# A change to a kernel

A Trainium2 kernel in raw Bass. Each change is traced through the code before it is run; then its result is given, and at the end why.

## The inputs

From the reference program:

~~~python
kernel_name = 'mk_adaln_attn_ffn_d1_seqx_r8_28af5c'
~~~

The reference program's inputs, by name, type and shape:

~~~text
x: float32 [16, 128, 128]
cond_1024: float32 [16, 128]
L0_cond_gate_w: float32 [384, 4]
L0_cond_gate_b: float32 [4]
L0_cond_time_w: float32 [128, 8]
L0_cond_time_b: float32 [8]
L0_cond_ew1: float32 [4, 128, 512]
L0_cond_eb1: float32 [4, 512]
L0_cond_ew2: float32 [4, 512, 128]
L0_cond_eb2: float32 [4, 128]
L0_cond_sw1: float32 [128, 512]
L0_cond_sb1: float32 [512]
L0_cond_sw2: float32 [512, 128]
L0_cond_sb2: float32 [128]
L0_attn_in_proj_w: float32 [772, 128]
L0_attn_conv_w: float32 [512, 4]
L0_attn_conv_b: float32 [512]
L0_attn_dt_bias: float32 [4]
L0_attn_A_log: float32 [4]
L0_attn_D: float32 [4]
L0_attn_norm_w: float32 [256]
L0_attn_out_proj_w: float32 [128, 256]
L0_cond2_weight_matrix: float32 [256, 128]
L0_cond2_W_proj: float32 [128, 128]
L0_cond2_b_proj: float32 [128]
L0_ffn_w1: float32 [512, 128]
L0_ffn_b1: float32 [512]
L0_ffn_w2: float32 [128, 512]
L0_ffn_b2: float32 [128]
~~~

## The kernel

This version passes the check below. Parts that the changes do not touch are left out, as marked.

~~~python
import concourse.bass as bass
from concourse import mybir
from contextlib import ExitStack
import math
class Order:
    def __init__(self, eng, sem):
        self.eng, self.sem, self.count = eng, sem, 0
    def step(self, ins):
        self.count += 1
        ins.then_inc(self.sem, 1)
        return self.count
    def wait(self, mark=None):
        self.eng.wait_ge(self.sem, self.count if mark is None else mark)
    def link(self, ins):
        self.step(ins)
        self.wait()
def build(nc, x, cond, gate_w, gate_b, time_w, time_b, ew1, eb1, ew2, eb2, sw1, sb1, sw2, sb2,
# ... lines 18 to 24 left out
    AX = mybir.AxisListType
    P = 128
    B, L, DM = x.shape
# ... lines 28 to 30 left out
    DI = out_w.shape[1]
    JI = DI // P
    NH = dt_bias.shape[0]
    HD = DI // NH
    CD = conv_w.shape[0]
    JC = CD // P
    KW = conv_w.shape[1]
    F = f_w1.shape[0]
    FC = F // P
    GB = 4
    NG = B // GB
    GT = GB * L
    GP = GB // 2
    L3 = L // 3
    EPS = 1e-5
# ... lines 46 to 48 left out
    GR = GB * NH
    XS, WS, CS, IS = 8.0, 1024.0, 8.0, 64.0
    XC = JI
    ctx = ExitStack()
    with ctx:
        def sb(name, shape, dt=f32):
            return ctx.enter_context(nc.sbuf_tensor(name, shape, dt))
        def sem(name):
            return ctx.enter_context(nc.semaphore(name))
        bank = [ctx.enter_context(nc.psum_tensor(f"bank{i}", [P, 512], f32)) for i in range(8)]
# ... lines 59 to 154 left out
        dt_all = sb("dt_all", [P, B, NH])
        dA_all = sb("dA_all", [P, GR])
# ... lines 157 to 162 left out
        x_dt = sb("x_dt", [P, GB, DI])
# ... lines 164 to 166 left out
        y_ms = sb("y_ms", [P, GB])
# ... lines 168 to 180 left out
        wmean = sb("wmean", [P, 2])
        wscale = sb("wscale", [P, 2])
        ssq = sb("ssq", [P, 2, 2, GB])
        amax = sb("amax", [P, 2, 2, GB])
        ms = sb("ms", [P, 2, 2, GB])
        rr = sb("rr", [P, 2, 2, GB])
        cl = sb("cl", [P, 2, 2, GB])
        inv = sb("inv", [P, 2, 2, GB])
# ... lines 189 to 195 stand in the diff
        q1 = sb("q1", [P, GT], bf16)
        q1_T = sb("q1_T", [P, GT], bf16)
        h_sq = sb("h_sq", [P, F])
        q2 = sb("q2", [P, GB, F], bf16)
        q2_T = sb("q2_T", [P, GB, F], bf16)
        y_out = sb("y_out", [P, GB, DM])
        names = """proj_in shared_in experts_in down_s_in downs_in bias_in in_in ffn_in gate_in mix_in rows_in
            dA_out dA_in out_sent v_order p_order ident_ready idle_ready consts
# ... lines 204 to 207 left out
            c_T_psum c_hi_ready c_lo_ready dt_psum dt_in dt_exp dt_w dt_ln dt_mul dA_ready dA_T_psum dA_row_ready dA_psum D_diag_ready
            in_psum in_hi_ready in_ready in_tap_ready out_ready
# ... lines 210 to 217 stand in the diff
        ROWS = 5
        LAST = NG - 1
        def col(c, n=1):
            return cols[:, c:c + n]
        IN_PARTS = ((slice(0, X0), bank[7][:, 0:X0]), (slice(X0, TAP0), bank[6][:, DI:2 * DI]),
                    (slice(TAP0, TAP0 + 2 * BC), bank[4][:, :]), (slice(TAP0 + 2 * BC, TAP0 + 4 * BC), bank[5][:, :]))
        def grp(t, g):
            return t[:, g * GB:(g + 1) * GB, :].rearrange("p b d -> p (b d)")
        def ffn_bank(g, b):
# ... lines 227 to 232 stand in the diff
            return bank[c % 2] if g else bank[(0, 1, 2, 0)[c]]
        def done(g, p=None):
            return g + 1 if p is None else LAST + 1 + p
        def batches(p=None):
            return range(GB) if p is None else range(2 * p, 2 * p + 2)
        def span(p=None):
            return slice(0, GB) if p is None else slice(2 * p, 2 * p + 2)
        def over(p=None, n=DM):
            return slice(0, GB * n) if p is None else slice(2 * p * n, (2 * p + 2) * n)
# ... lines 242 to 245 left out
        def _(sp):
# ... lines 247 to 256 left out
            for lo in (0, 32, 64):
                for dst, src in ((b2_rows[lo:lo + E, :], eb2),
                                 (b2_rows[lo + E:lo + E + 1, :], sb2.rearrange("(c p) -> c p", p=P))):
                    sp.dma_start(dst, src).then_inc(s["bias_in"], 16)
            for dst, src in ((in_nat[:, :, :], in_w[0:6 * P, :].rearrange("(c p) d -> p c d", p=P)),
# ... lines 262 to 267 left out
                sp.dma_start(dst, src).then_inc(s["in_in"], 16)
            for dst, src in ((w1_nat[:, :, :], f_w1.rearrange("(c p) d -> p c d", p=P)), (w2_nat[:, :], f_w2),
                             (b1_sb[:, :], f_b1.partition_broadcast(P)), (b2_sb[:, :], f_b2.partition_broadcast(P))):
                sp.dma_start(dst, src).then_inc(s["ffn_in"], 16)
            sp.dma_start(proj_sb[:, :], proj_w).then_inc(s["proj_in"], 16)
            def spread_decays(g):
# ... lines 274 to 276 left out
                if g:
                    sp.wait_ge(s["scan_done"], g * GB)
                sp.dma_start(dA_bc[:, :, :].rearrange("p b n -> p (b n)"),
                             dA_dram[g, :].partition_broadcast(P)).then_inc(s["dA_in"], 16)
            def send(g, p=None):
# ... lines 282 to 288 stand in the diff
                    send(g - 2)
            send(LAST - 2)
            send(LAST - 1)
            for p in range(GP):
                send(LAST, p)
            sp.wait_ge(s["out_sent"], 16 * (LAST + GP))
        @block.gpsimd
        def _(pool):
# ... lines 297 to 312 left out
            order.wait()
# ... lines 314 to 321 left out
            order.wait()
# ... lines 323 to 325 left out
            order.wait()
            pool.sem_inc(s["consts"], 1)
            order.step(pool.tensor_copy(identb[:, :], ident[:, :]))
            order.wait()
# ... lines 330 to 333 left out
            order.wait()
# ... lines 335 to 342 left out
            def residual(g):
                pool.wait_ge(s["y_added"], (g + 1) * GB)
                pool.wait_ge(s["dA_ready"], g + 1)
# ... lines 346 to 359 left out
            def times_D(g):
                pool.wait_ge(s["x_ready"], (g + 1) * XC)
                if g:
                    pool.wait_ge(s["y_g_ready"], g * GP)
# ... lines 364 to 368 left out
            def norm_power(g, p=None):
                pool.wait_ge(s["ms_ready"], done(g, p))
                pool.tensor_tensor(y_r[:, span(p)], y_ms[:, span(p)], minus_half[:, span(p)], ALU.pow)\
                    .then_inc(s["yr_ready"], 1)
            def add_b2(g):
                pool.wait_ge(s["r_grp_ready"], (g + 1) * GB)
                pool.tensor_tensor(res[:, g * GB:(g + 1) * GB, :], r_grp[:, :, :],
                                   b2_sb[:, :].unsqueeze(1).broadcast_to([P, GB, DM]), ALU.add)\
                    .then_inc(s["res_b2_ready"], 1)
            def quant_power(g, k, p=None):
                pool.wait_ge(s[f"ssq{k + 1}"], g * GB + batches(p).stop)
                order.link(pool.tensor_scalar(ms[:, g % 2, k, span(p)], ssq[:, g % 2, k, span(p)], EPS * (DM, F)[k], None,
# ... lines 381 to 386 stand in the diff
            order.link(pool.tensor_copy(b2_first[64:NR, :], b2_rows[64:NR, :]))
            order.link(pool.tensor_tensor(b2_parts[64:NR, :], b2_rows[64:NR, :], b2_first[64:NR, :], ALU.subtract))
# ... lines 389 to 392 left out
            for k in range(KW):
# ... lines 394 to 411 left out
            f, m = LAST - 1, LAST
            norm_power(m, 0)
# ... lines 414 to 419 stand in the diff
            quant_power(m, 1, 1)
        @block.scalar
        def _(act):
# ... lines 423 to 425 left out
            for src, c in small:
                act.dma_start(rows[c:c + src.shape[0], :], src).then_inc(s["rows_in"], 16)
            assert len(small) == ROWS
            for dst, src in ((time_w_sb[:, :], time_w),
# ... lines 430 to 432 left out
                act.dma_start(dst, src).then_inc(s["gate_in"], 16)
# ... lines 434 to 456 left out
            def shared_gelu(g, c):
# ... lines 458 to 460 left out
                act.activation(hid_s[:, g % 2, c, :], shared_bank(g, c)[:, :], ACT.Gelu_apprx_tanh, bias=col(C_SB1 + c),
                               scale=1.0 / (XS * WS)).then_inc(s["gelu_s_done"], 1)
            def slot_gelu(g, u):
# ... lines 464 to 467 left out
                for c in range(HC):
                    at = slice(c * L, (c + 1) * L)
                    ins = act.activation(hid[:, u % 4, at], bank[u % 2][:, at], ACT.Gelu_apprx_tanh,
                                         bias=slot_bias[:, b, k, c:c + 1], scale=1.0 / (XS * WS))
                ins.then_inc(s["gelu_done"], 1)
            def copy_shared(g):
                act.wait_ge(s["down_s_done"], g + 1)
                if g:
                    act.wait_ge(s["c_T_psum"], g * GP)
                    act.wait_ge(s["res_ready"], g)
                act.copy(c_grp[:, :, :].rearrange("p b d -> p (b d)"), bank[3][:, :]).then_inc(s["y_s_copied"], 1)
            def first_parts(g, p):
                act.wait_ge(s["c_T_psum"], g * GP + p + 1)
                act.activation(c_hi[:, g * GT + 2 * p * L:g * GT + (2 * p + 2) * L], bank[2 + p][:, 0:2 * L], ACT.Copy,
                               scale=CS).then_inc(s["c_hi_ready"], 1)
            def in_first(n):
                at, src = IN_PARTS[n]
                act.wait_ge(s["in_psum"], n + 1)
                act.activation(in_hi[:, at], src, ACT.Copy, scale=IS).then_inc(s["in_hi_ready"], 1)
# ... lines 487 to 505 left out
            def decay_exp(g):
                act.wait_ge(s["dt_mul"], g + 1)
                act.activation(dA_all[:, :], dt_t[0][:, :], ACT.Exp, scale=-1.0).then_inc(s["dt_exp"], 1)
            def last_tap(g, j):
                act.wait_ge(s["xr_psum"], g * XC + j + 1)
                if g:
                    act.wait_ge(s["xs_T_psum"], g * GP)
# ... lines 513 to 515 left out
            def silu_x(g, j):
                act.wait_ge(s["x_conv_ready"], g * XC + j + 1)
                act.activation(xbc[:, j, :], xbc[:, j, :], ACT.Silu, bias=col(C_CB + j),
                               scale=1.0 / (CS * IS)).then_inc(s["x_ready"], 1)
            def silu_bc(g, n):
# ... lines 521 to 523 left out
                act.activation(xbc[:, JI + n, :], bank[n][:, :], ACT.Silu, bias=col(C_CB + JI + n),
                               scale=1.0 / (CS * IS)).then_inc(s["bc_ready"], 1)
            def silu_z(g, j):
                act.wait_ge(s["z_psum"], g * JI + j + 1)
                if g:
                    act.wait_ge(s["y_g_ready"], g * GP)
                act.activation(z_act[:, j, :], bank[j][:, :], ACT.Silu, scale=1.0 / (CS * IS)).then_inc(s["z_ready"], 1)
# ... lines 531 to 535 left out
            def squares(g, p):
                act.wait_ge(s["y_g_ready"], g * GP + p + 1)
                if g:
                    act.wait_ge(s["ss_psum"], g)
                act.activation(y_sq[:, :, pair_cols(p)], y_g[:, :, pair_cols(p)], ACT.Square).then_inc(s["y_sq_ready"], 1)
            def copy_r_T(g, p=None):
                act.wait_ge(s["rT_psum"], done(g, p))
                if g:
                    act.wait_ge(s["e_psum"], g)
                src = bank[5][:, :] if p is None else bank[2 + p][:, 0:2 * L]
                act.copy(r_T[:, over(p, L)], src).then_inc(s["rT_ready"], 1)
            def copy_e(g, p=None):
                act.wait_ge(s["e_psum"], done(g, p))
                if g:
                    act.wait_ge(s["q1_ready"], g)
                src = bank[4][:, :] if p is None else bank[4 + p][:, 0:2 * DM]
                act.copy(e_grp[:, span(p), :].rearrange("p b d -> p (b d)"), src).then_inc(s["e_ready"], 1)
            def squares_1(g, p=None):
                act.wait_ge(s["e_ready"], done(g, p))
                for b in batches(p):
                    act.activation(e_sq[:, b * DM:(b + 1) * DM], e_grp[:, b, :], ACT.Square,
                                   accum_out=ssq[:, g % 2, 0, b:b + 1])\
                        .then_inc(s["ssq1"], 1)
            def copy_q1_T(g, p=None):
                act.wait_ge(s["q1T_psum"], done(g, p))
                if g:
                    act.wait_ge(s["h_psum"], g * GB)
                if p is None:
                    act.copy(q1_T[:, :], bank[7][:, 0:GT // 2].bitcast(bf16)).then_inc(s["q1T_ready"], 1)
                else:
                    act.activation(q1_T[:, over(p, L)], bank[p][:, 0:2 * L], ACT.Copy, bias=-MAGIC)\
                        .then_inc(s["q1T_ready"], 1)
            def gelu(g, b):
                act.wait_ge(s["h_pre_ready"], g * GB + b + 1)
                act.activation(h_of(g)[:, b, :], h_of(g)[:, b, :], ACT.Gelu).then_inc(s["h_act_ready"], 1)
            def squares_2(g, b):
                act.wait_ge(s["h_act_ready"], g * GB + b + 1)
                if g + b:
                    act.wait_ge(s["ssq2"], g * GB + b)
                act.activation(h_sq[:, :], h_of(g)[:, b, :], ACT.Square,
                               accum_out=ssq[:, g % 2, 1, b:b + 1]).then_inc(s["ssq2"], 1)
            def copy_q2_T(g, b):
                act.wait_ge(s["q2T_psum"], g * GB + b + 1)
# ... lines 579 to 584 stand in the diff
            for c in range(HC):
                shared_gelu(0, c)
# ... lines 587 to 607 left out
            for g in range(NG):
# ... lines 609 to 648 left out
                copy_r_T(g)
# ... lines 650 to 655 left out
                first_parts(e, 1)
                if e < LAST:
# ... lines 658 to 676 stand in the diff
            squares_2(f, 2)
            copy_q1_T(m, 1)
            squares_2(f, 3)
            for p in range(GP):
                for b in batches(p):
                    gelu(m, b)
                for b in batches(p):
# ... lines 684 to 690 stand in the diff
            order = Order(dve, s["v_order"])
            v, link = nc.vector, order.link
# ... lines 693 to 715 left out
            v.memset(q2_T[:, 0, :], 0.0).then_inc(s["idle_ready"], 1)
# ... lines 717 to 724 left out
            order.wait()
# ... lines 726 to 739 left out
            v.tensor_reduce(gmax[:, :], gl[:, :], AX.X, ALU.max, negate=True).then_inc(s["gl_ready"], 1)
# ... lines 741 to 759 left out
            order.wait()
# ... lines 761 to 784 left out
            order.wait()
# ... lines 786 to 790 left out
            order.wait()
# ... lines 792 to 799 left out
            def add_slots(g, p):
                dve.wait_ge(s["y_s_copied"], g + 1)
                dve.wait_ge(s["down_done"], g * U + 4 * p + 4)
                order.wait(w_slot_at)
                at = bank[2 + p][:, :].rearrange("q (b k d) -> q b k d", k=K, d=DM)
                first = []
                for k in range(K):
                    for b in range(2):
                        if k:
                            order.wait(first[b])
# ... lines 810 to 816 left out
            def second_parts(g, p):
                dve.wait_ge(s["c_hi_ready"], g * GP + p + 1)
# ... lines 819 to 822 left out
            def in_second(n):
                at, src = IN_PARTS[n]
# ... lines 825 to 827 left out
            def out_weights():
# ... lines 829 to 831 left out
                for h in range(NH):
                    lo = h % 2 * HD
                    order.step(v.tensor_copy(D_col[lo:lo + HD, h // 2:h // 2 + 1], D_all[lo:lo + HD, h:h + 1]))
                order.wait()
                dve.sem_inc(s["out_ready"], 1)
            def weight_means():
# ... lines 838 to 844 stand in the diff
                link(v.tensor_copy(uw[:, :], bank[6][0:B, 0:P]))
                exact_parts(uw[:, :], uw_rest, uw_parts, B)
                for k in range(3):
                    order.step(v.tensor_copy(uw_rows[32 * k:32 * k + B, :], uw_parts[:, k, :]))
                order.wait()
                dve.sem_inc(s["uw_ready"], 1)
            def steps(g):
                return dt_all[:, g * GB:(g + 1) * GB, :].rearrange("p b h -> p (b h)")
# ... lines 853 to 863 left out
            def step_sums(g):
                dve.wait_ge(s["dt_exp"], 2 * g + 2)
                v.tensor_scalar(dt_t[2][:, :], dt_t[1][:, :], 1.0, None, ALU.add).then_inc(s["dt_w"], 1)
# ... lines 867 to 869 left out
            def step_decays(g):
# ... lines 871 to 874 left out
                v.tensor_tensor(dt_t[0][:, :].rearrange("p (b h) -> p b h", h=NH), dt_all[:, g * GB:(g + 1) * GB, :],
                                A_pos[:, :].unsqueeze(1).broadcast_to([P, GB, NH]), ALU.mult).then_inc(s["dt_mul"], 1)
            def decay_starts(g):
                dve.wait_ge(s["dt_exp"], 2 * g + 3)
                v.memset(dA_all[0:1, :], 0.0).then_inc(s["dA_ready"], 1)
# ... lines 880 to 884 left out
            def conv_x(g, k):
                back = KW - 1 - k
                for j in range(XC):
                    if k == KW - 2:
                        dve.wait_ge(s["x_tap_ready"], g * XC + j + 1)
                    else:
                        order.wait(tap_at[j])
                    acc = xbc[:, j, :].rearrange("p (b t) -> p b t", t=L)[:, :, back:]
                    raw = bank[4 + j][:, :].rearrange("p (b t) -> p b t", t=L)[:, :, 0:L - back]
                    ins = v.scalar_tensor_tensor(out=acc, in0=raw, scalar=conv_w_sb[:, j, k:k + 1], in1=acc,
                                                 op0=ALU.mult, op1=ALU.add)
                    if k:
                        tap_at[j] = order.step(ins)
                    else:
                        ins.then_inc(s["x_conv_ready"], 1)
            tap_at = {}
            def x_times_dt(g, p):
                dve.wait_ge(s["xs_T_psum"], g * GP + p + 1)
                if g:
                    dve.wait_ge(s["y_psum"], g * GB)
                dtb = dt_all[:, g * GB + 2 * p:g * GB + 2 * p + 2, :].rearrange("p b h -> p (b h)")
                v.tensor_tensor(x_dt[:, 2 * p:2 * p + 2, :].rearrange("p b (h q) -> p (b h) q", q=HD),
                                bank[5 - p][:, :].rearrange("p (m q) -> p m q", q=HD),
                                dtb.unsqueeze(2).broadcast_to([P, 2 * NH, HD]),
                                ALU.mult).then_inc(s["x_dt_ready"], 1)
            def scan(g, b):
                if b == 0:
                    dve.wait_ge(s["consts"], 2)
                    if g:
# ... lines 914 to 920 stand in the diff
                v.tensor_tensor_scan(out=mixer[:, b, :], data0=decays,
                                     data1=ident4[:, :, :].rearrange("p h t -> p (h t)"), initial=0.0,
                                     op0=ALU.mult, op1=ALU.add).then_inc(s["scan_done"], 1)
            def mix(g, b):
                dve.wait_ge(s["scan_done"], g * GB + b + 1)
                dve.wait_ge(s["g_copied"], g + 1)
                v.tensor_tensor(mixer[:, b, :].rearrange("p (h t) -> p h t", t=L),
                                mixer[:, b, :].rearrange("p (h t) -> p h t", t=L),
                                g_sb[:, b * L:(b + 1) * L].unsqueeze(1).broadcast_to([P, NH, L]),
                                ALU.mult).then_inc(s["mix_ready"], 1)
            def gate_y(g, p):
                dve.wait_ge(s["z_ready"], (g + 1) * JI)
                dve.wait_ge(s["y_psum"], g * GB + 2 * p + 2)
                if g:
                    dve.wait_ge(s["out_proj_psum"], g)
                    dve.wait_ge(s["y_sq_ready"], g * GP)
                at = pair_cols(p)
                y = bank[4 + p][:, :].rearrange("q (j n) -> q j n", j=JI)
                if g < LAST:
                    dve.wait_ge(s["xD_ready"], g + 1)
                    link(v.tensor_tensor(y_g[:, :, at], y, xD[:, :, at], ALU.add))
                    y = y_g[:, :, at]
                v.tensor_tensor(y_g[:, :, at], y, z_act[:, :, at], ALU.mult).then_inc(s["y_g_ready"], 1)
            def sum_halves(g, p):
# ... lines 945 to 954 stand in the diff
                dve.wait_ge(s["res_ready"], g + 1)
                if g:
                    dve.wait_ge(s["rT_psum"], g)
                    dve.wait_ge(s["res_b2_ready"], g)
                for b in batches(p):
                    src = bank[4][:, b * DM:(b + 1) * DM] if p is None else bank[p][:, b % 2 * DM:(b % 2 + 1) * DM]
# ... lines 961 to 974 stand in the diff
                at = span(p)
                dve.wait_ge(s[f"rr{k + 1}"], done(g, p))
                order.wait(inv_at[g, k, p])
# ... lines 978 to 990 stand in the diff
                    ins = v.tensor_scalar(q1_f[:, b * DM:(b + 1) * DM], e_grp[:, b, :],
                                          qm[:, g % 2, 0, b:b + 1], MAGIC, ALU.mult, ALU.add)
                    if not as_f32(g, 0):
                        order.step(ins)
                if not as_f32(g, 0):
                    order.wait()
                    if g:
                        dve.wait_ge(s["q1T_psum"], g)
                    ins = v.tensor_scalar(q1[:, over(p)], q1_f[:, over(p)], MAGIC, None, ALU.subtract)
# ... lines 1000 to 1014 stand in the diff
                    .then_inc(s["q2_f_ready"], 1)
            def whole_2(g, b):
                dve.wait_ge(s["q2_f_ready"], g * GB + b + 1)
                if g:
                    dve.wait_ge(s["q2T_psum"], g * GB)
                v.tensor_scalar(q2[:, b, :], h_of(g)[:, b, :], MAGIC, None, ALU.subtract).then_inc(s["q2_ready"], 1)
            def copy_q2_T(g, b):
                dve.wait_ge(s["q2T_psum"], g * GB + b + 1)
                if g:
                    dve.wait_ge(s["o_psum"], g)
                if as_f32(g, 1):
                    v.tensor_scalar(q2_T[:, b, :], ffn_bank(g, b)[:, :], MAGIC, None, ALU.subtract)\
                        .then_inc(s["q2T_ready"], 1)
                else:
# ... lines 1029 to 1040 stand in the diff
            in_second(0)
            in_second(1)
            out_weights()
# ... lines 1044 to 1050 left out
            for g in range(NG):
# ... lines 1052 to 1054 left out
                    scales_in(f, 0)
                step_sums(g)
                step_decays(g)
# ... lines 1058 to 1065 stand in the diff
                decay_rows(g)
                conv_x(g, 1)
                conv_x(g, 0)
                if f >= 0:
                    for b in range(GB):
                        scale_h(f, b)
                scan(g, 0)
                scan(g, 1)
                x_times_dt(g, 0)
# ... lines 1075 to 1101 left out
                mean_square(g)
                if f >= 0:
                    round_2(f, 2)
                    round_2(f, 3)
                    whole_2(f, 2)
# ... lines 1107 to 1113 stand in the diff
                if f >= 0:
                    copy_q2_T(f, 2)
                    copy_q2_T(f, 3)
                largest_1(g)
                inverses(g, 0)
                add_slots(e, 1)
                second_parts(e, 1)
# ... lines 1121 to 1165 stand in the diff
            for p in range(GP):
# ... lines 1167 to 1182 stand in the diff
        def _(pe):
            mm, tr = pe.matmul, pe.transpose
            def keep_busy(n, w, moving):
                for _ in range(n):
                    mm(bank[0][:, :], w, moving, start=True, stop=True)
            idle = q2_T[:, 0, 0:P], q2_T[:, 0, :]
# ... lines 1189 to 1288 left out
            def project_dt(g):
                pe.wait_ge(s["in_ready"], 1)
                pe.wait_ge(s["c_lo_ready"], g * GP + 2)
                w = slice(DI, DI + NH)
                for b in range(GB):
                    at = slice(g * GT + b * L, g * GT + (b + 1) * L)
# ... lines 1295 to 1307 stand in the diff
                pe.wait_ge(s["dA_ready"], g + 1)
                tr(bank[3][0:GR, 128:128 + L], dA_all[:, :], ident[:, :]).then_inc(s["dA_T_psum"], 1)
            def x_proj(g, j):
                if g:
                    pe.wait_ge(s["rT_ready"], g)
                    pe.wait_ge(s["e_ready"], g)
                pe.wait_ge(s["in_ready"], len(IN_PARTS))
                w, at = slice(X0 + j * P, X0 + (j + 1) * P), slice(g * GT, (g + 1) * GT)
                three(bank[4 + j][:, :], in_hi[:, w], in_lo[:, w], c_hi[:, at], c_lo[:, at]).then_inc(s["xr_psum"], 1)
            def conv_proj(g, n, taps):
                if taps[0] == 0:
                    if g < LAST:
                        pe.wait_ge(s["gelu_s_done"], (g + 1) * HC + 3 + n)
                    else:
                        pe.wait_ge(s["gelu_done"], g * U + U - 1 + n)
                dst = bank[n][:, :].rearrange("p (b t) -> p b t", t=L)
                hi = c_hi[:, g * GT:(g + 1) * GT].rearrange("p (b t) -> p b t", t=L)
                lo = c_lo[:, g * GT:(g + 1) * GT].rearrange("p (b t) -> p b t", t=L)
                for k in taps:
                    w0 = TAP0 + (KW - 1 - k) * BC + n * P
                    w = slice(w0, w0 + P)
                    to, of = slice(k, L), slice(0, L - k)
                    mm(dst[:, :, to], in_hi[:, w], hi[:, :, of], start=(k == 0), stop=False)
                    mm(dst[:, :, to], in_hi[:, w], lo[:, :, of], start=False, stop=False)
                    ins = mm(dst[:, :, to], in_lo[:, w], hi[:, :, of], start=False, stop=(k == KW - 1))
                if taps[-1] == KW - 1:
                    ins.then_inc(s["bc_psum"], 1)
# ... lines 1335 to 1338 left out
            def transpose_x(g, p):
                pe.wait_ge(s["x_ready"], (g + 1) * XC)
                for b in range(2):
                    for j in range(JI):
                        ins = tr(bank[5 - p][:, (b * JI + j) * P:(b * JI + j + 1) * P],
                                 xbc[:, j, (2 * p + b) * L:(2 * p + b + 1) * L], ident[:, :])
                ins.then_inc(s["xs_T_psum"], 1)
            def c_dot_b(g):
# ... lines 1347 to 1349 left out
                else:
                    pe.wait_ge(s["c_lo_ready"], g * GP + 1)
# ... lines 1352 to 1355 left out
            def heads(g, b):
                p = b // 2
                pe.wait_ge(s["x_dt_ready"], g * GP + 2)
                if g == LAST and b % 2 == 0:
                    pe.wait_ge(s["D_diag_ready"], JI)
                    for j in range(JI):
                        mm(bank[4 + p][:, j * 2 * L:(j + 1) * 2 * L], D_diag[:, j, :], xbc[:, j, pair_cols(p)],
                           start=(j == 0), stop=False)
                pe.wait_ge(s["mix_ready"], g * GB + b + 1)
                for h in range(NH):
                    lo = h % 2 * HD
                    at = (h // 2 * 2 + b % 2) * L
                    ins = mm(bank[4 + p][lo:lo + HD, at:at + L], x_dt[:, b, h * HD:(h + 1) * HD],
                             mixer[:, b, h * L:(h + 1) * L], start=(g < LAST),
                             stop=(g < LAST or b % 2 == 1 and h >= NH - 2))
                ins.then_inc(s["y_psum"], 1)
            def out_proj(g, p):
                pe.wait_ge(s["y_g_ready"], g * GP + p + 1)
# ... lines 1374 to 1381 left out
            def sum_squares(g, p=None):
                if p is None:
                    pe.wait_ge(s["y_g_ready"], (g + 1) * GP)
                    pe.wait_ge(s["y_sum_ready"], (g + 1) * GP)
# ... lines 1386 to 1388 left out
                else:
                    pe.wait_ge(s["y_sq_ready"], g * GP + p + 1)
# ... lines 1391 to 1394 left out
                ins.then_inc(s["ss_psum"], 1)
            def transpose_r(g, p=None):
                pe.wait_ge(s["r_grp_ready"], g * GB + batches(p).stop)
                if p is None:
                    pe.wait_ge(s["ms_ready"], g + 1)
# ... lines 1400 to 1402 left out
                ins.then_inc(s["rT_psum"], 1)
            def mix_condition(g, p=None):
# ... lines 1405 to 1407 left out
                else:
                    pe.wait_ge(s["y_g_ready"], g * GP + p + 1)
# ... lines 1410 to 1415 left out
            def mix_product(g, p=None):
                to = bank[4][:, :] if p is None else bank[4 + p][:, 0:2 * P]
                pe.wait_ge(s["rT_ready"], done(g, p))
# ... lines 1419 to 1421 left out
                ins.then_inc(s["e_psum"], 1)
            def transpose_q1(g, p=None):
                pe.wait_ge(s["q1_ready"], done(g, p))
                if p is not None:
                    pe.wait_ge(s["r_grp_ready"], g * GB + batches(p).stop)
                elif g:
                    pe.wait_ge(s["y_out_ready"], g)
# ... lines 1429 to 1436 left out
                ins.then_inc(s["q1T_psum"], 1)
            def ffn_up(g, b):
                pe.wait_ge(s["q1T_ready"], done(g, b // 2 if g == LAST else None))
                if g == LAST:
                    pe.wait_ge(s["e_ready"], done(g, b // 2))
                else:
                    if b >= 2:
# ... lines 1444 to 1449 stand in the diff
                pe.wait_ge(s["q2_f_ready" if as_f32(g, 1) else "q2_ready"], g * GB + b + 1)
                if g == LAST or b < 2:
                    pe.wait_ge(s["h_pre_ready"], (g + 1) * GB)
                else:
                    pe.wait_ge(s["q2T_ready"], g * GB + b - 1)
                for c in range(FC):
                    if as_f32(g, 1):
                        ins = tr(ffn_bank(g, b)[:, c * L:(c + 1) * L], h_of(g)[:, b, c * P:(c + 1) * P], ident[:, :])
                    else:
                        ins = tr(ffn_bank(g, b)[:, c * L // 2:(c + 1) * L // 2].bitcast(bf16),
                                 q2[:, b, c * P:(c + 1) * P], identb[:, :])
                ins.then_inc(s["q2T_psum"], 1)
# ... lines 1462 to 1474 stand in the diff
            pe.wait_ge(s["up_lo_ready"], 1)
            for c in range(3):
                shared_up(0, c)
            pe.wait_ge(s["spread_ready"], 1)
            mm(bank[3][:, 0:B * (K * E + K)], ones[0:B, :], spread[:, :, :].rearrange("k b e -> k (b e)"),
# ... lines 1480 to 1504 left out
            tr(bank[7][:, DI:DI + NH], in_nat_dt[:, :], ident[0:NH, 0:NH]).then_inc(s["in_psum"], 1)
# ... lines 1506 to 1528 left out
            mm(bank[7][:, 0:2], ones[:, :], wsum[:, :], start=True, stop=True).then_inc(s["sum_psum"], 1)
# ... lines 1530 to 1541 left out
            for g in range(NG):
# ... lines 1543 to 1554 left out
                else:
                    pe.wait_ge(s["out_ready"], 1)
                    pe.wait_ge(s["proj_in"], 16)
                    mm(bank[6][:, 0:B], proj_sb[:, :], col(C_COND, B), start=True, stop=True).then_inc(s["u_psum"], 1)
# ... lines 1559 to 1575 left out
                if f < 0:
                    pe.wait_ge(s["u_ready"], 1)
                    pe.wait_ge(s["mix_in"], 16)
                    mm(bank[6][0:B, 0:P], u_T[:, :], mix_sb[:, 0, :], start=True, stop=True).then_inc(s["uw_psum"], 1)
# ... lines 1580 to 1601 left out
                else:
                    pe.wait_ge(s["uw_ready"], 1)
                    for k, q in enumerate((w1_q, w2_q)):
                        pe.wait_ge(s["w_q_ready"], k + 1)
                        for c in range(FC):
                            src = q[:, c, :] if k == 0 else q[:, c * P:(c + 1) * P]
# ... lines 1608 to 1625 left out
                    shared_up(e + 1, 2)
                transpose_c(e, 1)
# ... lines 1628 to 1653 stand in the diff
                transpose_r(m, p)
            for p in range(GP):
                mix_product(m, p)
            keep_busy(6, identb[:, :], w1_qT[:, :])
            for p in range(GP):
                transpose_q1(m, p)
                for b in batches(p):
                    ffn_up(m, b)
# ... lines 1662 to 1690 left out
~~~

## The check

Each version is built for the chip and then run in the instruction-level simulator with its race detector on. The run must end, and the outputs must be finite and agree with the reference within bounds. A version can fail by a data race, a semaphore race, a deadlock, NaN or inf, wrong values, a read of memory that it has not written, or a refusal by the build. The simulator fills memory that was never written with NaN and refuses most reads of bytes that still belong to an earlier tile.

## Change 1, to the kernel above

~~~diff
--- before.py
+++ after.py
@@ -189,7 +189,7 @@
         qm = sb("qm", [P, 2, 2, GB])
         qs = sb("qs", [P, 2, 2, GB])
         qk = sb("qk", [P, 2, 2, GB])
-        wmean_127 = sb("wmean_127", [P, 2])
+        wmean_root = sb("wmean_root", [P, 2])
         e_grp = sb("e_grp", [P, GB, DM])
         e_sq = sb("e_sq", [P, GT])
         q1_f = sb("q1_f", [P, GT])
@@ -210,8 +210,8 @@
             abs_done sum_psum wmean_ready w_q_ready w_qT_psum w_qT_ready
             xr_psum x_tap_ready x_conv_ready x_ready bc_psum bc_ready z_psum z_ready xD_ready xs_T_psum x_dt_ready g_psum g_copied scan_done mix_ready
             y_psum y_g_ready y_sq_ready y_sum_ready ss_psum ms_ready yr_ready out_proj_psum r_grp_ready res_b2_ready
-            rT_psum rT_ready e_psum e_ready ssq1 rr1 q1_ready q1T_psum q1T_ready h_psum h_pre_ready h_act_ready
-            ssq2 rr2 q2_f_ready q2_ready q2T_psum q2T_ready o_psum y_out_ready""".split()
+            rT_psum rT_ready e_psum e_ready ssq1 amax1 rr1 qk1 q1_ready q1T_psum q1T_ready h_psum h_pre_ready h_act_ready
+            ssq2 amax2 rr2 qk2 q2_f_ready q2_ready q2T_psum q2T_ready o_psum y_out_ready""".split()
         s = {n: sem(n) for n in names}
         x_in = [sem(f"x_in{g}") for g in range(NG)]
         X_BANK = (7, 4, 5, 6)
@@ -227,6 +227,10 @@
             return bank[(2, 4, 3, 5)[b]] if g == LAST else bank[6 + b % 2]
         def h_of(g):
             return dA_bc if g == LAST else h_buf
+        def out_of(g):
+            return e_sq[:, :].rearrange("p (b d) -> p b d", d=DM) if g == LAST else y_out
+        def decay_bank(b):
+            return bank[(3, 2, 6, 3)[b]]
         def as_f32(g, k):
             return g >= LAST - k
         def shared_bank(g, c):
@@ -282,7 +286,7 @@
                 sp.wait_ge(s["y_out_ready"], done(g, p))
                 at = batches(p)
                 sp.dma_start(out[g * GB + at.start:g * GB + at.stop, :, :].rearrange("b t d -> t b d"),
-                             y_out[:, span(p), :]).then_inc(s["out_sent"], 16)
+                             out_of(g)[:, span(p), :]).then_inc(s["out_sent"], 16)
             for g in range(LAST):
                 spread_decays(g)
                 if g >= 2:
@@ -381,6 +385,12 @@
                                               ALU.add))
                 pool.tensor_tensor(rr[:, g % 2, k, span(p)], ms[:, g % 2, k, span(p)], minus_half[:, span(p)], ALU.pow)\
                     .then_inc(s[f"rr{k + 1}"], 1)
+                pool.wait_ge(s[f"rr{k + 1}"], done(g, p) if k == 0 or g == LAST else g + 1)
+                pool.wait_ge(s[f"amax{k + 1}"], done(g, p) if k == 0 else g * GB + batches(p).stop)
+                order.link(pool.tensor_tensor(qs[:, g % 2, k, span(p)], amax[:, g % 2, k, span(p)], rr[:, g % 2, k, span(p)],
+                                              ALU.mult))
+                pool.tensor_scalar(qk[:, g % 2, k, span(p)], qs[:, g % 2, k, span(p)], 1e-5 / math.sqrt((DM, F)[k]),
+                                   wmean_root[:, k:k + 1], ALU.max, ALU.mult).then_inc(s[f"qk{k + 1}"], 1)
             pool.wait_ge(s["bias_in"], 16 * 7)
             for lo in (0, 32):
                 order.link(pool.tensor_copy(b2_parts[lo:lo + E + 1, :], b2_rows[lo:lo + E + 1, :]))
@@ -414,6 +424,7 @@
             norm_power(m, 1)
             quant_power(m, 0, 0)
             quant_power(m, 0, 1)
+            pool.wait_ge(s["h_psum"], m * GB + 1)
             add_b2(m)
             quant_power(f, 1)
             quant_power(m, 1, 0)
@@ -579,6 +590,19 @@
                 if g:
                     act.wait_ge(s["o_psum"], g)
                 act.activation(q2_T[:, b, :], ffn_bank(g, b)[:, :], ACT.Copy, bias=-MAGIC).then_inc(s["q2T_ready"], 1)
+            def mean_square(g, p):
+                act.wait_ge(s["ss_psum"], done(g, p))
+                act.activation(y_ms[:, span(p)], bank[p][:, 2 * DM:2 * DM + 2], ACT.Copy, scale=1.0 / DI, bias=EPS)\
+                    .then_inc(s["ms_ready"], 1)
+            def x_times_dt(g, p):
+                act.wait_ge(s["xs_T_psum"], g * GP + p + 1)
+                act.wait_ge(s["y_psum"], g * GB)
+                for b in batches(p):
+                    for h in range(NH):
+                        at = slice(b % 2 * DI + h * HD, b % 2 * DI + (h + 1) * HD)
+                        ins = act.activation(x_dt[:, b, h * HD:(h + 1) * HD], bank[5 - p][:, at], ACT.Copy,
+                                             scale=dt_all[:, g * GB + b, h:h + 1])
+                ins.then_inc(s["x_dt_ready"], 1)
             def condition():
                 act.wait_ge(s["u_psum"], 1)
                 act.activation(u_T[:, :], bank[6][:, 0:B], ACT.Gelu, bias=col(C_PB)).then_inc(s["u_ready"], 1)
@@ -658,19 +682,23 @@
                     shared_gelu(e + 1, 2)
                     shared_gelu(e + 1, 3)
             f, m = LAST - 1, LAST
+            x_times_dt(m, 0)
+            x_times_dt(m, 1)
             act.preload_act_table_set("gelu_and_others")
+            gelu(f, 0)
+            gelu(f, 1)
             squares(m, 0)
             squares(m, 1)
-            gelu(f, 0)
-            gelu(f, 1)
+            mean_square(m, 0)
+            gelu(f, 2)
+            mean_square(m, 1)
+            gelu(f, 3)
             copy_r_T(m, 0)
-            copy_r_T(m, 1)
             copy_e(m, 0)
             squares_1(m, 0)
+            copy_r_T(m, 1)
             copy_e(m, 1)
             squares_1(m, 1)
-            gelu(f, 2)
-            gelu(f, 3)
             squares_2(f, 0)
             squares_2(f, 1)
             copy_q1_T(m, 0)
@@ -684,7 +712,7 @@
                     squares_2(m, b)
             for b in range(GB):
                 copy_q2_T(f, b)
-            for b in batches(1):
+            for b in range(3):
                 copy_q2_T(m, b)
         @block.vector
         def _(dve):
@@ -838,7 +866,8 @@
                 dve.wait_ge(s["sum_psum"], 1)
                 link(v.tensor_scalar(wmean[:, :], bank[7][:, 0:2], 1.0 / (F * DM), 1e-5, ALU.mult, ALU.max))
                 link(v.reciprocal(wscale[:, :], wmean[:, :]))
-                link(v.tensor_scalar(wmean_127[:, :], wmean[:, :], 1.0 / 127.0, None, ALU.mult))
+                for k in range(2):
+                    link(v.tensor_scalar(wmean_root[:, k:k + 1], wmean[:, k:k + 1], math.sqrt((DM, F)[k]) / 127.0, None, ALU.mult))
                 dve.sem_inc(s["wmean_ready"], 1)
             def condition_parts():
                 dve.wait_ge(s["uw_psum"], 1)
@@ -914,7 +943,7 @@
                         dve.wait_ge(s["y_psum"], g * GB)
                 if g == LAST:
                     dve.wait_ge(s["dA_psum"], b + 1)
-                    decays = bank[3 - b % 2][:, :]
+                    decays = decay_bank(b)[:, :]
                 else:
                     dve.wait_ge(s["dA_in"], 16 * (g + 1))
                     decays = dA_bc[:, b, :]
@@ -945,10 +974,9 @@
                 dve.wait_ge(s["y_sq_ready"], g * GP + p + 1)
                 at = pair_cols(p)
                 v.tensor_tensor(y_sq[:, 0, at], y_sq[:, 0, at], y_sq[:, 1, at], ALU.add).then_inc(s["y_sum_ready"], 1)
-            def mean_square(g, p=None):
-                dve.wait_ge(s["ss_psum"], done(g, p))
-                src = bank[5][:, 0:GB] if p is None else bank[p][:, 2 * DM:2 * DM + 2]
-                v.tensor_scalar(y_ms[:, span(p)], src, 1.0 / DI, EPS, ALU.mult, ALU.add).then_inc(s["ms_ready"], 1)
+            def mean_square(g):
+                dve.wait_ge(s["ss_psum"], g + 1)
+                v.tensor_scalar(y_ms[:, :], bank[5][:, 0:GB], 1.0 / DI, EPS, ALU.mult, ALU.add).then_inc(s["ms_ready"], 1)
             def add_residual(g, p=None):
                 dve.wait_ge(s["out_proj_psum"], done(g, p))
                 dve.wait_ge(s["yr_ready"], done(g, p))
@@ -961,14 +989,14 @@
                     v.scalar_tensor_tensor(out=r_grp[:, b, :], in0=src,
                                            scalar=y_r[:, b:b + 1], in1=res[:, g * GB + b, :],
                                            op0=ALU.mult, op1=ALU.add).then_inc(s["r_grp_ready"], 1)
-            amax_at, inv_at, qm_at = {}, {}, {}
+            inv_at, qm_at = {}, {}
             def largest_1(g, p=None):
                 dve.wait_ge(s["e_ready"], done(g, p))
-                amax_at[g, 0, p] = order.step(v.tensor_reduce(amax[:, g % 2, 0, span(p)], e_grp[:, span(p), :], AX.X,
-                                                              ALU.max, apply_absolute_value=True))
+                v.tensor_reduce(amax[:, g % 2, 0, span(p)], e_grp[:, span(p), :], AX.X, ALU.max, apply_absolute_value=True)\
+                    .then_inc(s["amax1"], 1)
             def inverses(g, k, p=None):
                 at = span(p)
-                order.wait(amax_at[g, k, p])
+                dve.wait_ge(s[f"amax{k + 1}"], done(g, p) if k == 0 else g * GB + batches(p).stop)
                 link(v.tensor_scalar(cl[:, g % 2, k, at], amax[:, g % 2, k, at], 1.0 / 127.0, 1e-32, ALU.mult, ALU.max))
                 inv_at[g, k, p] = order.step(v.reciprocal(inv[:, g % 2, k, at], cl[:, g % 2, k, at]))
             def scales_in(g, k, p=None):
@@ -978,13 +1006,6 @@
                 qm_at[g, k, p] = order.step(v.scalar_tensor_tensor(
                     out=qm[:, g % 2, k, at], in0=rr[:, g % 2, k, at], scalar=127.0 / 1e-5 * math.sqrt((DM, F)[k]),
                     in1=inv[:, g % 2, k, at], op0=ALU.mult, op1=ALU.min))
-            def scales_out(g, k, p=None):
-                at = span(p)
-                link(v.scalar_tensor_tensor(out=qs[:, g % 2, k, at], in0=amax[:, g % 2, k, at],
-                                            scalar=math.sqrt((DM, F)[k]), in1=rr[:, g % 2, k, at],
-                                            op0=ALU.mult, op1=ALU.mult))
-                link(v.tensor_scalar(qk[:, g % 2, k, at], qs[:, g % 2, k, at], 1e-5, wmean_127[:, k:k + 1],
-                                     ALU.max, ALU.mult))
             def round_1(g, p=None):
                 order.wait(qm_at[g, 0, p])
                 for b in batches(p):
@@ -1000,15 +1021,15 @@
                 ins.then_inc(s["q1_ready"], 1)
             def scale_h(g, b):
                 dve.wait_ge(s["h_psum"], g * GB + b + 1)
+                dve.wait_ge(s["qk1"], done(g, b // 2 if g == LAST else None))
                 if 0 < g < LAST:
                     dve.wait_ge(s["q2_ready"], g * GB)
                 v.scalar_tensor_tensor(out=h_of(g)[:, b, :], in0=ffn_bank(g, b)[:, :], scalar=qk[:, g % 2, 0, b:b + 1],
                                        in1=b1_sb[:, :], op0=ALU.mult, op1=ALU.add).then_inc(s["h_pre_ready"], 1)
             def largest_2(g, b):
                 dve.wait_ge(s["h_act_ready"], g * GB + b + 1)
-                mark = order.step(v.tensor_reduce(amax[:, g % 2, 1, b:b + 1], h_of(g)[:, b, :], AX.X, ALU.max,
-                                                  apply_absolute_value=True))
-                amax_at[g, 1, None] = amax_at[g, 1, b // 2] = mark
+                v.tensor_reduce(amax[:, g % 2, 1, b:b + 1], h_of(g)[:, b, :], AX.X, ALU.max, apply_absolute_value=True)\
+                    .then_inc(s["amax2"], 1)
             def round_2(g, b, p=None):
                 order.wait(qm_at[g, 1, p])
                 v.tensor_scalar(h_of(g)[:, b, :], h_of(g)[:, b, :], qm[:, g % 2, 1, b:b + 1], MAGIC, ALU.mult, ALU.add)\
@@ -1029,12 +1050,13 @@
                     v.tensor_copy(q2_T[:, b, :], ffn_bank(g, b)[:, 0:F // 2].bitcast(bf16)).then_inc(s["q2T_ready"], 1)
             def output(g, p=None):
                 dve.wait_ge(s["o_psum"], done(g, p))
+                dve.wait_ge(s["qk2"], done(g, p))
                 dve.wait_ge(s["res_b2_ready"], g + 1)
-                if g:
+                if 0 < g < LAST:
                     dve.wait_ge(s["out_sent"], g * 16)
                 for b in batches(p):
                     at = slice(b * DM, (b + 1) * DM) if p is None else slice(b % 2 * DM, (b % 2 + 1) * DM)
-                    ins = v.scalar_tensor_tensor(out=y_out[:, b, :], in0=bank[7 if p is None else 6 + p][:, at],
+                    ins = v.scalar_tensor_tensor(out=out_of(g)[:, b, :], in0=bank[7 if p is None else p][:, at],
                                                  scalar=qk[:, g % 2, 1, b:b + 1], in1=res[:, g * GB + b, :],
                                                  op0=ALU.mult, op1=ALU.add)
                 ins.then_inc(s["y_out_ready"], 1)
@@ -1058,8 +1080,6 @@
                 if f >= 0:
                     round_1(f)
                 decay_starts(g)
-                if f >= 0:
-                    scales_out(f, 0)
                 conv_x(g, 2)
                 if g == LAST:
                     break
@@ -1107,7 +1127,6 @@
                     whole_2(f, 3)
                 add_residual(g)
                 if f >= 0:
-                    scales_out(f, 1)
                     copy_q2_T(f, 0)
                     copy_q2_T(f, 1)
                 second_parts(e, 0)
@@ -1121,45 +1140,41 @@
                 if f >= 0:
                     output(f)
             f, m = LAST - 1, LAST
+            conv_x(m, 1)
+            conv_x(m, 0)
             scan(m, 0)
             scan(m, 1)
-            conv_x(m, 1)
-            conv_x(m, 0)
             scan(m, 2)
+            mix(m, 0)
+            mix(m, 1)
             scan(m, 3)
-            x_times_dt(m, 0)
-            x_times_dt(m, 1)
-            for b in range(GB):
-                mix(m, b)
+            mix(m, 2)
+            mix(m, 3)
+            scale_h(f, 0)
+            scale_h(f, 1)
             gate_y(m, 0)
             gate_y(m, 1)
-            scale_h(f, 0)
-            mean_square(m, 0)
-            scale_h(f, 1)
-            mean_square(m, 1)
+            scale_h(f, 2)
+            scale_h(f, 3)
             add_residual(m, 0)
             add_residual(m, 1)
-            scale_h(f, 2)
-            scale_h(f, 3)
+            largest_2(f, 0)
             largest_1(m, 0)
             inverses(m, 0, 0)
             largest_1(m, 1)
             inverses(m, 0, 1)
-            largest_2(f, 0)
             scales_in(m, 0, 0)
             round_1(m, 0)
             scales_in(m, 0, 1)
             round_1(m, 1)
-            scales_out(m, 0, 0)
-            scales_out(m, 0, 1)
             largest_2(f, 1)
+            largest_2(f, 2)
             scale_h(m, 0)
             scale_h(m, 1)
-            largest_2(f, 2)
+            largest_2(f, 3)
+            inverses(f, 1)
             scale_h(m, 2)
             scale_h(m, 3)
-            largest_2(f, 3)
-            inverses(f, 1)
             scales_in(f, 1)
             for b in range(GB):
                 round_2(f, b)
@@ -1167,16 +1182,11 @@
                 for b in batches(p):
                     largest_2(m, b)
                 inverses(m, 1, p)
-            scales_out(f, 1)
-            for p in range(GP):
                 scales_in(m, 1, p)
                 for b in batches(p):
                     round_2(m, b, p)
-            scales_out(m, 1, 0)
-            for b in batches(0):
-                copy_q2_T(m, b)
             output(f)
-            scales_out(m, 1, 1)
+            copy_q2_T(m, 3)
             output(m, 0)
             output(m, 1)
         @block.tensor
@@ -1295,13 +1305,14 @@
                     ins = three(bank[3][:, b * NH:(b + 1) * NH], c_hi[:, at], c_lo[:, at], in_hi[:, w], in_lo[:, w])
                 ins.then_inc(s["dt_psum"], 1)
             def broadcast_dA(b):
-                if b < 2:
-                    pe.wait_ge(s["dA_ready"], LAST + 1)
-                else:
-                    pe.wait_ge(s["scan_done"], LAST * GB + b - 1)
+                pe.wait_ge(s["dA_ready"], LAST + 1)
+                if b == 2:
+                    pe.wait_ge(s["q2T_ready"], (LAST - 1) * GB)
+                if b == 3:
+                    pe.wait_ge(s["scan_done"], LAST * GB + 1)
                 for h in range(NH):
                     r = b * NH + h
-                    ins = mm(bank[3 - b % 2][:, h * L:(h + 1) * L], dA_all[:, r:r + 1].broadcast_to([P, P]),
+                    ins = mm(decay_bank(b)[:, h * L:(h + 1) * L], dA_all[:, r:r + 1].broadcast_to([P, P]),
                              ident[:, :], start=True, stop=True)
                 ins.then_inc(s["dA_psum"], 1)
             def transpose_dA(g):
@@ -1444,6 +1455,8 @@
                         pe.wait_ge(s["h_pre_ready"], g * GB + b - 1)
                     elif g:
                         pe.wait_ge(s["q2T_ready"], g * GB)
+                if g == LAST - 1 and b == 0:
+                    pe.wait_ge(s["scan_done"], LAST * GB + 3)
                 mm(ffn_bank(g, b)[:, :], q1_T[:, b * L:(b + 1) * L], w1_qT[:, :], start=True, stop=True)\
                     .then_inc(s["h_psum"], 1)
             def transpose_q2(g, b):
@@ -1462,13 +1475,11 @@
             def ffn_down(g, p=None):
                 if p is None:
                     pe.wait_ge(s["q2T_ready"], (g + 1) * GB)
-                else:
-                    pe.wait_ge(s["y_out_ready"], g)
                 for n, b in enumerate(batches(p)):
                     if p is not None:
                         pe.wait_ge(s["q2T_ready"], g * GB + b + 1)
                     for c in range(FC):
-                        ins = mm(bank[7 if p is None else 6 + p][:, n * DM:(n + 1) * DM], q2_T[:, b, c * L:(c + 1) * L],
+                        ins = mm(bank[7 if p is None else p][:, n * DM:(n + 1) * DM], q2_T[:, b, c * L:(c + 1) * L],
                                  w2_qT[:, c, :], start=(c == 0), stop=(c == FC - 1))
                 ins.then_inc(s["o_psum"], 1)
             pe.wait_ge(s["x_lo_ready"], 1)
@@ -1628,26 +1639,28 @@
                 if e < LAST:
                     shared_up(e + 1, 3)
             f, m = LAST - 1, LAST
+            conv_proj(m, 1, range(KW))
             broadcast_dA(0)
             broadcast_dA(1)
-            conv_proj(m, 1, range(KW))
+            broadcast_dA(2)
             transpose_q1(f)
             z_proj(m, 0)
             z_proj(m, 1)
-            broadcast_dA(2)
+            broadcast_dA(3)
             c_dot_b(m)
-            broadcast_dA(3)
+            transpose_x(m, 0)
+            transpose_x(m, 1)
             ffn_up(f, 0)
             ffn_up(f, 1)
-            transpose_x(m, 0)
-            transpose_x(m, 1)
-            for b in range(GB):
-                heads(m, b)
+            heads(m, 0)
+            heads(m, 1)
+            heads(m, 2)
+            heads(m, 3)
+            ffn_up(f, 2)
+            ffn_up(f, 3)
             for p in range(GP):
                 out_proj(m, p)
                 sum_squares(m, p)
-            ffn_up(f, 2)
-            ffn_up(f, 3)
             for p in range(GP):
                 mix_condition(m, p)
             for p in range(GP):
~~~

### Trace

1. Hunks in order.
 - `wmean_127` becomes `wmean_root`, same shape. New semaphores: amax1, qk1, amax2, qk2.
 - `out_of` sends the last group's output to `e_sq`. `decay_bank` is (3,2,6,3). `send` follows `out_of`.
 - Pool `quant_power` now also writes `qs` and `qk`; the pool tail waits on h_psum before `add_b2(m)`.
 - ScalarE gains `mean_square(g,p)` and `x_times_dt`, a new tail order, and `copy_q2_T(m,b)` for b = 0..2 instead of 2, 3.
 - VectorE: `wmean_root`, the scan's bank, `mean_square` for whole groups only, amax semaphores, `scales_out` gone, qk1/qk2 waits, `output` from bank p, a new tail, `copy_q2_T(m,3)` instead of 0, 1.
 - TensorE: `broadcast_dA` waits, a scan_done wait in `ffn_up(f,0)`, `ffn_down` to bank p without its y_out_ready wait, a new tail order.

2. Scale arithmetic. Formerly max(amax·√n·rr, 1e-5)·wmean/127. Now max(amax·rr, 1e-5/√n)·(wmean·√n/127). These are equal. Pool operands are all in SBUF. Who writes `wmean_root` before the pool reads it? VectorE does, in `weight_means`, whose call is in left-out lines. The pool waits on amax1, so the order holds if that call precedes `largest_1(0)`; nothing printed contradicts this.

3. Reuse of `amax` and `qk`, which alternate by g%2. `largest_1(g+2)` rewrites amax after `scale_h(g)` waited on qk1, and the pool's read precedes that increment. Slot k=1 is covered by qk2 in `output(g)`. The pool rewrites qk only after amax1 or amax2 of group g, which VectorE raises after the group g-2 readers. Closed. The rr2 counts are LAST for f, then LAST+1 and LAST+2 for m, matching `done`.

4. Decay banks. Bank 6 gets `broadcast_dA(2)` after q2T_ready >= (LAST-1)*GB, so all four copies of group LAST-2 have left banks 6 and 7. `ffn_up(f,0)` rewrites bank 6 only after scan_done >= LAST*GB+3, so after scan(m,2). Bank 3 is rewritten for b=3 after scan_done >= LAST*GB+1, scan(m,0). VectorE runs scans 0, 1, 2, then mixes 0 and 1, then scan 3. The mixes need c_dot_b, which TensorE reaches after broadcast 3, and that needs only scan 0. No cycle there.

5. ScalarE `x_times_dt`. With NH=4 and HD=64, the columns b%2*256+h*64 agree with the transposes' (b*JI+j)*P. The per-partition scale is `dt_all[:, ..., h:h+1]`; the Trainium skill's ScalarE page states that scale may be a [128,1] operand. dt_all is final before conv_x(m,0), which leads to x_ready and xs_T_psum. x_dt's old reader is covered by y_psum >= g*GB. Heads rewrite banks 4 and 5 only after x_dt_ready >= LAST*GP+2. Closed.

6. `mean_square(m,p)` reads bank p on ScalarE while `add_residual(m,p)` reads bank p on VectorE. The Trainium skill's PSUM page says two engines reading one bank and quadrant collide. But add_residual waits on yr_ready done(m,p), produced by norm_power after ms_ready done(m,p). Ordered.

7. Tail progress. ScalarE's gelu(f,2) needs scale_h(f,2), after gate_y on VectorE and after ffn_up(f,2) on TensorE, both behind heads, which need only mixes, x_dt and D_diag. mean_square(m,0) needs sum_squares, which needs squares(m,0), issued earlier on ScalarE. copy_e(m,0) before copy_r_T(m,1) is harmless: TensorE issues mix_product(m,0) before (m,1). The pool's h_psum wait precedes quant_power(f,1); VectorE reaches scale_h(m) before scales_in(f,1). No cycle found in the printed lines.

8. `e_sq` as output. squares_1(m,1) finishes before rr1 LAST+2, which VectorE awaits in scales_in(m,0,1), before output(m,·). GT = GB*DM = 512, so the view fits.

9. q2T_ready in the last group. ScalarE runs `for b in range(3): copy_q2_T(m, b)`, each adding 1. VectorE runs `copy_q2_T(m, 3)` after `output(f)`, also adding 1. Question: does anything order VectorE's increment after ScalarE's three?
 VectorE waits `q2T_psum >= m*GB+4` and `o_psum >= m`. Its preceding output(f) waits o_psum LAST, qk2 LAST and res_b2_ready. o_psum LAST follows ScalarE's four copies for f, not those for m. transpose_q2(m,3) takes the branch `if g == LAST or b < 2: pe.wait_ge(s["h_pre_ready"], ...)`, so it does not wait on q2T_ready. Nothing there requires ScalarE's third copy for m, that of b=2.

10. The waits that consume it. `ffn_down(m,1)` waits q2T_ready >= m*GB+3 before reading `q2_T[:, 2, ...]`, then m*GB+4. Let B = m*GB. After ScalarE's copies of b=0 and 1 the count is B+2. The third increment may be ScalarE's for b=2 or VectorE's for b=3. If VectorE's arrives first, the count is B+3 and the matmul reads column block 2 before ScalarE has written it.
 TensorE's tail calls are left out. Could their order save it? transpose_q2(m,3) must precede ffn_down(m,1) on TensorE, since that call itself waits for B+4, which needs VectorE's copy, which needs that transpose. So both copies can be in flight at the B+3 wait under any workable order, unless a wait in the left-out tail separates them; none is visible in the printed functions. If all four transposes come before ffn_down(m,0), its waits B+1 and B+2 are open in the same way.

11. Was the old arrangement safe? VectorE copied b=0 and 1 before `output(f)`, and ffn_down(m,p) had `pe.wait_ge(s["y_out_ready"], g)`. With y_out_ready >= LAST both VectorE increments had landed, so B+1 and B+2 were VectorE's, and B+3 and B+4 could only be ScalarE's in its program order. The diff removes that wait. Bank 7 no longer needs it because m's outputs moved to banks 0 and 1, but it also made the counts unambiguous, and no replacement orders ScalarE's copies against VectorE's.

12. Remaining places. ffn_down(m,p) writes bank p, last read by ScalarE copy_q1_T(m,p), ahead of ffn_up(m) and everything after it. out_sent is awaited only while 0 < g < LAST, with y_out used up to group f; consistent.

13. Weighing. Scales, decay banks, moved ScalarE work and the output buffer close on printed waits. The fault left is on q2T_ready: ScalarE and VectorE increment it without mutual order, and the B+3 wait can be met by either. The unsynchronised read of q2_T is its consequence. Banks 3 and 5 being separate, no collision is met sooner. The forecast is a semaphore race.

Verdict before the run: it fails with a semaphore race (chance of passing: 12 in 100).

### Result

The version failed with a semaphore race.

~~~text
SemaphoreRace: PE (I-5107) waits for semaphore $226 q2T_ready >= 15, which can be met by Activation (I-969) (incremented it to 15) and also by DVE (I-1854) (incremented it to 16): on hardware the wait may pass after either.
~~~

## Trying a fix

Steps 9 to 11 found it. The message's `q2T_ready >= 15` is PE's B+3 wait, with B = 12; Activation's 15 is `copy_q2_T(m, 2)`, DVE's 16 is `copy_q2_T(m, 3)`. The repair tried here is to order DVE's increment after Activation's three while keeping the split.

~~~diff
--- before.py
+++ after.py
@@ -1187,4 +1187,5 @@
                     round_2(m, b, p)
             output(f)
+            dve.wait_ge(s["q2T_ready"], m * GB + 3)
             copy_q2_T(m, 3)
             output(m, 0)
~~~

Only ScalarE can now raise the count from 12 to 15, so the waits for 13, 14 and 15 are unambiguous and 16 follows them. ScalarE's three copies need `q2T_psum` and `o_psum` of group f, neither of which needs VectorE's last copy, so no cycle shows. `output(f)` already precedes the wait. The remaining risk is a second fault hidden behind this one, such as in the left-out TensorE tail, where banks 0 and 1 now hold outputs. Chance of passing: 83 in 100.

The patched version passed the check.

The pass bears out that the unordered increment of `q2T_ready` was the fault; the patched version was not run on a chip. The added wait cures it and keeps the split of the copies. It gives up an overlap: VectorE's copy of slot 3, and `output(m, 0)` behind it, now wait for ScalarE's copy of slot 2, though the slots are disjoint. The wait follows `output(f)`, so that output is not held back.

## Why change 1 failed

The message names a wait for 15 that either of two increments can meet. An increment that a wait does not count is safe when it is ordered after the wait, or after the increments that the wait counted. VectorE's increment here is ordered after neither. Before the change, the wait on `y_out_ready` in `ffn_down` put both of VectorE's increments before TensorE's waits on `q2T_ready`. A chip could be harmed too (not run): the Trainium skill's architecture page says engines run in parallel and synchronize only through semaphores, so the matmul could read stale slot 2.

The trace in hindsight. Steps 9 and 10 decided it, and they hold; step 11 names the removed protection correctly. Its assignment of the counts is more than the printed lines show: nothing printed put ScalarE's increments after VectorE's. The old code was safe because both of VectorE's increments had landed before TensorE's waits, so that 15 and 16 could be reached only with ScalarE's first and second increments included.

Step 10 rested partly on left-out TensorE tail calls; the result settles that they put no separating wait in front of that matmul. Its conditional remark that the waits B+1 and B+2 (13 and 14) are open in the same way is not named by the message. In the patched version these waits are unambiguous, since VectorE's increment now follows all three of ScalarE's. Its pass supports, in the simulator, the closings of steps 2 to 8 and 12.

To carry over. When a change redistributes copies between two engines that increment one semaphore, or drops a wait that looks needed only for a bank, recheck each intermediate count: list which engine's increments can make it up, and what orders them against each other and against the wait.
